# A change to a kernel

A Trainium2 kernel in raw Bass. Each change is traced through the code before it is run; then its result is given, and at the end why.

## The inputs

The reference program's inputs, by name, type and shape:

~~~text
L0_attn_x: float32 [2, 1024, 512]
L0_attn_Wq: float32 [512, 512]
L0_attn_bq: float32 [512]
L0_attn_Bq: float32 [16, 512]
L0_attn_Aq: float32 [512, 16]
L0_attn_Wk: float32 [512, 512]
L0_attn_bk: float32 [512]
L0_attn_Bk: float32 [16, 512]
L0_attn_Ak: float32 [512, 16]
L0_attn_Wv: float32 [512, 512]
L0_attn_bv: float32 [512]
L0_attn_Bv: float32 [16, 512]
L0_attn_Av: float32 [512, 16]
L0_attn_Wo: float32 [512, 512]
L0_attn_bo: float32 [512]
L0_attn_Bo: float32 [16, 512]
L0_attn_Ao: float32 [512, 16]
L0_ffn_Wg: float32 [512, 8]
L0_ffn_W1: float32 [8, 512, 704]
L0_ffn_W3: float32 [8, 512, 704]
L0_ffn_W2: float32 [8, 704, 512]
L0_ffn_sw1: float32 [512, 704]
L0_ffn_sw3: float32 [512, 704]
L0_ffn_sw2: float32 [704, 512]
~~~

## The kernel

This version passes the check below. Parts that the changes do not touch are left out, as marked.

~~~python
from contextlib import ExitStack
import concourse.bass as bass
from concourse import mybir
F32 = mybir.dt.float32
FR = mybir.dt.float32r
BF16 = mybir.dt.bfloat16
U32 = mybir.dt.uint32
ACT = mybir.ActivationFunctionType
ALU = mybir.AluOpType
AX = mybir.AxisListType
P = 128
B, L, D = 2, 1024, 512
T = B * L
NT = T // P
DC = D // P
HEADS = 16
HD = D // HEADS
HG = P // HD
NG = HEADS // HG
RANK = 16
LORA = 8.0 / RANK
SCALE = float(HD) ** -0.5
HALF = 512
KC = L // P
E = 8
CAP = T // E
F = 704
# ... lines 28 to 34 stand in the diff
        self.nc, self.at, self.end = nc, start, end
    def __call__(self, name, shape, dt):
        size = mybir.dt.size(dt)
        for n in shape[1:]:
            size *= n
        t = self.nc.alloc_sbuf_tensor_at(name, shape, dt, offset=self.at)
        self.at += (size + 31) // 32 * 32
        assert self.at <= self.end, (name, self.at, self.end)
        return t
class Chain:
    def __init__(self, eng, sem, base=0):
        self.eng, self.sem, self.base, self.k = eng, sem, base, 0
# ... lines 47 to 50 left out
RING = 4
WORK, SCORE = 3, 2
def smax_uses(ahead, start=0, stop=HG * HALF // P * 2):
    return [("smax", ahead, hh, qt, n) for hh in range(HG) for qt in range(HALF // P) for n in range(2)][start:stop]
EARLY = (12, 12)
EVEN = ("mmlvl mm pm m pm m mp mo "
        "mmqp m e m mm mi vmm i "
        "v m iv mm r v m mm "
        "mi v mn mm vm - v mm")
ODD = ("m vl mo mm lvm m ei mm "
       "pm im pp m mmi pmm q vvv "
       "imm mp m mpp m nrpq v m "
       "mpm m mpm vv mm p mm mqp")
LAST_EVEN = ("m ll m mm m vm mm oe "
             "m mm m m iv - mm v "
# ... lines 66 to 71 left out
HALVES = 4 * NG
SUMS = [6] * (HALVES - 2) + [5, 4]
def adds(n):
    return sum(2 * (k - 1) for k in SUMS[:n])
# ... lines 76 to 83 stand in the diff
        text = LAST_ODD if slot == 3 else LAST_EVEN
    else:
        text = ODD if slot % 2 else EVEN
    return [() if word == "-" else tuple(word) for word in text.split()]
def half_uses(slot, last):
    odd = slot % 2
    uses = smax_uses(1, EARLY[odd]) + ([] if last and slot >= 2 else smax_uses(2, 0, EARLY[1 - odd]))
    order = []
    for work in half_order(slot, last):
        for w in work:
            if w == "m":
                order.append(uses.pop(0))
            elif w == "r":
                order.append(("mrow",))
# ... lines 98 to 104 left out
        self.first = isinstance(g, int) and g == 0 and h == 0
# ... lines 106 to 109 left out
        before = len(PRO_USES) if self.first else n_uses(h + 3, last and h > 0)
        self.before = before
# ... lines 112 to 142 left out
def emit(nc, ctx, x, W, bias, bo, Bm, Am, Wg, W1, W3, W2, sw1, sw3, sw2, out):
    sems = {}
    def sem(name):
        if name not in sems:
            sems[name] = ctx.enter_context(nc.semaphore(name))
        return sems[name]
    bank = [ctx.enter_context(nc.psum_tensor(f"bank{i}", [P, 512], F32))[:] for i in range(8)]
    work, score_bank = bank[0:WORK], bank[WORK:WORK + SCORE]
    pj, ov, dn = bank[5:8]
    wt_d = nc.dram_tensor("wt_d", [4, 2, P, DC, D], F32).ap()
    v_d = nc.dram_tensor("v_d", [T, D], F32).ap()
# ... lines 154 to 157 left out
    x_rows = x.rearrange("b l d -> (b l) d")
# ... lines 159 to 162 left out
    xT = [keep(f"xT{s}", [P, DC, T], FR) for s in ("hi", "lo")]
    ident = keep("ident", [P, P], F32)
    ones32 = keep("ones32", [P, HD], F32)
    zeros = keep("zeros", [P, D // 8], F32)
    region = keep.at
    V_BYTES = KC * P * 4
    att = Arena(nc, region, nc.sbuf_usable_end)
    Qs = [att("Qs0", [P, HG, L], FR)]
    Ks = [att("Ks0", [P, HG, L], FR)]
    plane = [[att(f"plane_{m}{s}", [P, L], FR) for s in ("hi", "lo")] for m in "qk"]
    Wsl = att("Wsl", [P, 2, 2, DC, P], FR)
    V = [att(f"V{i}", [P, KC, P], F32) for i in range(2)]
    small_at = att.at
# ... lines 176 to 178 left out
    mrow = att("mrow", [16, P], FR)
    attn_sb = [att(f"attn_sb{i}", [P, HALF], F32) for i in range(2)]
    att.at += HALF * 4
    overlay = att.at
    Qs.append(att("Qs1", [P, HG, L], FR))
    Ks.append(att("Ks1", [P, HG, L], FR))
    prob = [att(f"prob{i}", [P, HG, HALF], F32) for i in range(RING)]
    sum_at = att.at - RING * HG * HALF * 4
    psum = att("psum", [P, HG, HALF], F32)
# ... lines 188 to 200 stand in the diff
    xr = [early(f"xr{i}", [P, D], F32) for i in range(4)]
    at = [[early(f"at{i}{s}", [P, DC, P], FR) for s in ("hi", "lo")] for i in range(2)]
    bo_bc = early("bo_bc", [P, D], F32)
    early_end = early.at
    w13 = [[early(f"w13_{c}{s}", [P, 2, DC, P], FR) for s in ("hi", "lo")] for c in range(2)]
# ... lines 206 to 209 left out
    mid = Arena(nc, small_at - V_BYTES, overlay)
    raw2 = [mid(f"raw2_{i}", [P, D], F32) for i in range(2)]
    r3 = {n: mid(f"r3_{n}", [P, NT, E], F32) for n in ("lg", "d", "ex", "c", "oh", "s0", "s1", "io")}
    r2 = {n: mid(f"r2_{n}", [P, NT], F32) for n in ("mx", "sm", "gate", "em", "ps", "keep", "flat", "t")}
    tri = mid("tri", [P, P], BF16)
    allone = mid("allone", [P, P], BF16)
    oh_bf = mid("oh_bf", [P, NT, E], BF16)
    sidx = mid("sidx", [P, NT], U32)
# ... lines 218 to 226 left out
    xdi = [late(f"xdi{i}", [P, D], F32) for i in range(2)]
    late_at = late.at
    w13 += [[late(f"w13_{c}{s}", [P, 2 if c < FC - 1 else 1, DC, P], FR) for s in ("hi", "lo")] for c in (4, 5)]
    gate = Arena(nc, late_at, late.at)
    wgp = [gate(f"wgp{s}", [P, DC, P], FR) for s in ("hi", "lo")]
    lgT = gate("lgT", [E, T], F32)
    ffn = Arena(nc, region, early_end)
    w2 = [ffn(f"w2{s}", [P, FC, D], FR) for s in ("hi", "lo")]
    sa = [ffn(f"sa{i}", [P, 512], F32) for i in range(2)]
    hid = [[ffn(f"hid{i}{s}", [P, 512], FR) for s in ("hi", "lo")] for i in range(2)]
    oe_sb = [ffn(f"oe_sb{i}", [P, D], F32) for i in range(2)]
    block = ctx.enter_context(nc.Block())
    def score_at(v, i):
        if v.n == HALVES - 1:
            return (score_bank + work)[i % (SCORE + WORK)]
        return score_bank[i % SCORE]
    def f32(ap):
# ... lines 244 to 249 stand in the diff
        return bass.ds(i * 512 + j * P, P)
    def slot_cols(k, j):
        return slice(k * CAP + j * P, k * CAP + (j + 1) * P)
    def up_cols(wd, c):
        return wd.rearrange("(c p) h -> p c h", p=P)[:, :, c * P:min((c + 1) * P, F)]
    @block.sync
    def _(sp):
# ... lines 257 to 282 stand in the diff
                    sp.dma_start(f32(Wsl[:, m, s]), wt_d[m, s][:, :, bass.ds(c, P)]).then_inc(sem("qk"[m] + "_ld"), 16)
                sp.dma_start(bcol[:, m:m + 1],
                             bias[m][bass.ds(c, P)].rearrange("(p o) -> p o", o=1)).then_inc(sem("qk"[m] + "_ld"), 16)
        def load_v(b, c):
            sp.dma_start(V[b][:], v_rows[:, b * KC:(b + 1) * KC, bass.ds(c, P)]).then_inc(sem(f"v_ld{b}"), 16)
        def stack(b, m, pair):
            dst, parts = ((Qs[b], (0, 1, 0)), (Ks[b], (0, 0, 1)))[m]
            for hh in (2 * pair, 2 * pair + 1):
                for r, s in enumerate(parts):
                    sp.dma_start(f32(dst[32 * r:32 * r + 32, hh, :]),
                                 f32(plane[m][s][32 * hh:32 * hh + 32, :])).then_inc(sem(f"{'qk'[m]}_stack_{pair}"), 16)
        def put_mrow(b, hf, need):
            sp.wait_ge(sem("wk_done"), need)
            for hh in range(HG):
                sp.dma_start(f32(Qs[b][96:97, hh, hf * HALF:(hf + 1) * HALF]),
                             f32(mrow[4 * hh:4 * hh + 4, :])).then_inc(sem("mrow_ld"), 16)
        def next_mrow(v):
            if ("mrow",) in v.uses:
                put_mrow((v.slot + 1) % 4 // 2, 1 - v.hf, value(v.number(v.find(("mrow",)) + 1)))
        def stack_unit(b, k_need, q_need, v=None):
            sp.wait_ge(sem("pj_done"), k_need)
            stack(b, 1, 0)
            sp.wait_ge(sem("pj_done"), q_need)
            stack(b, 0, 0)
            if v is not None:
                next_mrow(v)
            stack(b, 1, 1)
            stack(b, 0, 1)
        for i in range(2):
# ... lines 312 to 330 stand in the diff
                c, need = value((v.g + 1) * P), value(v.projected())
                sp.wait_ge(sem("pj_done"), need)
                load_slot(c)
            if v.last and v.slot == 2:
# ... lines 335 to 337 left out
            if v.last and v.slot == 1:
                sp.wait_ge(sem("zeros"), 1)
                sp.dma_start(xd_d.rearrange("(p n) (a b) -> p (n a) b", p=P, a=8),
                             zeros[:].unsqueeze(1).to_broadcast([P, E * CAP // P * 8, D // 8])).then_inc(sem("xd_zero"), 16)
# ... lines 342 to 344 left out
                    sp.wait_ge(sem(f"at_st{hf}"), 16 * 2 * NG)
                for t in range(4):
                    load_tile(t)
            if not v.first:
# ... lines 349 to 354 stand in the diff
            sp.dma_start(wg_raw[:], Wg.rearrange("(c p) e -> p c e", p=P)).then_inc(sem("wg_ld"), 16)
        def load_tile(t):
            if t >= 4:
                sp.wait_ge(sem("at_lo"), t - 3)
# ... lines 359 to 361 left out
            sp.dma_start(xr[t % 4][:], x_rows[t * P:(t + 1) * P, :]).then_inc(sem(f"xr_ld{t % 4}"), 16)
# ... lines 363 to 416 left out
        sp.wait_ge(sem("gate_put"), 16 * NT)
# ... lines 418 to 428 left out
        for t in range(NT):
            sp.wait_ge(sem("out_rdy"), t + 1)
            sp.dma_start(out_rows[t * P:(t + 1) * P, :], rows[:, t]).then_inc(sem("out_st"), 16)
        sp.wait_ge(sem("out_st"), 16 * NT)
    @block.gpsimd
    def _(po):
        po.memset(ident[:], 0.0).then_inc(sem("blank"), 1)
        po.memset(ones32[:], 1.0).then_inc(sem("const"), 1)
        po.memset(zeros[:], 0.0).then_inc(sem("zeros"), 1)
# ... lines 438 to 467 stand in the diff
            for kc in range(1, SUMS[n]):
                for p in range(2):
                    pr = slice(2 * p, 2 * p + 2)
                    po.wait_ge(sem("exp_done"), n * (HG * KC) + (HG * kc + 2 * p + 2))
                    if kc > 1:
                        po.wait_ge(sem("sum_done"), adds(n) + (2 * (kc - 2) + p + 1))
                    po.tensor_tensor(psum[:, pr], (prob[0] if kc == 1 else psum)[:, pr], prob[kc % RING][:, pr],
                                     ALU.add).then_inc(sem("sum_done"), 1)
# ... lines 476 to 481 left out
        def residual(i):
            for j in range(4):
                po.wait_ge(sem(f"xr_ld{j}"), i * 16 + 16)
                po.tensor_tensor(xr[j][:], xr[j][:], bo_bc[:], ALU.add).then_inc(sem("xb_rdy"), 1)
# ... lines 486 to 493 left out
        po.affine_select(out=tri[:], in_=tri[:], compare_op=ALU.is_ge, fill=0.0, base=0,
                         pattern=[[1, P]], channel_multiplier=-1).then_inc(sem("rt_const"), 1)
# ... lines 496 to 514 left out
        po.wait_ge(sem("acc_done"), NT // 2)
        for i in range(2):
            po.wait_ge(sem(f"oe_st{i}"), 16 * E)
        for t in range(NT):
            po.indirect_dma_start(out=rows[:, t, :], out_offset=None, in_=oe_d,
                                  in_offset=bass.IndirectOffsetOnAxis(ap=sidx[:, t:t + 1], axis=0),
                                  bounds_check=E * CAP - 1, oob_is_err=False,
                                  compute_op=ALU.add).then_inc(sem(f"all_added{t}"), 16)
    @block.tensor
    def _(pe):
        def split3(dst, lhs, rhs):
            for dc in range(DC):
                for k, (a, b) in enumerate(SPLIT):
                    mm = nc.tensor.matmul(dst, lhs(a, dc), rhs(b, dc), start=dc == 0 and k == 0,
                                          stop=dc == DC - 1 and k == 2)
            return mm
        def turn(dst, src):
            for c in range(DC):
                mm = nc.tensor.transpose(dst[:, c * P:(c + 1) * P], src[:, c * P:(c + 1) * P], ident[:])
# ... lines 534 to 584 stand in the diff
                if n is not None:
                    pe.wait_ge(sem("pj_done"), n)
            cols = slice(b * L + ph * HALF, b * L + (ph + 1) * HALF)
            for dc in quarters:
                for k, (a, p) in enumerate(SPLIT):
                    mm = nc.tensor.matmul(pj, Wsl[:, m, a, dc, :], xT[p][:, dc, cols], start=dc == 0 and k == 0,
                                          stop=dc == DC - 1 and k == 2)
            if DC - 1 in quarters:
                mm.then_inc(sem("pj_full"), 1)
        def use(j, kind, slot, nm_need):
            dst = work[j % WORK]
            if kind[0] == "smax":
                _, ahead, hh, qt, part = kind
                b, hf = (slot + ahead) % 4 // 2, (slot + ahead) % 2
                q0 = hf * HALF + qt * P
                mm = nc.tensor.matmul(dst, Qs[b][0:96, hh, q0:q0 + P], Ks[b][0:96, hh, part * 512:part * 512 + 512],
                                      start=True, stop=True)
            else:
# ... lines 603 to 623 stand in the diff
            kc, hh = i // HG, i % HG
            ring = SCORE + WORK if v.n == HALVES - 1 else SCORE
            if i >= ring:
                pe.wait_ge(sem("exp_done"), v.halves(HG * KC, i - ring + 1))
            elif i >= SCORE:
                pe.wait_ge(sem("wk_done"), v.number(0))
            elif not v.first:
                held = max(k for k in range(HG * KC) if k % SCORE == i)
                pe.wait_ge(sem("exp_done"), v.halves(HG * KC, held + 1 - HG * KC))
            nc.tensor.matmul(score_at(v, i), Ks[v.b][0:97, hh, kc * P:(kc + 1) * P],
                             Qs[v.b][0:97, hh, v.hf * HALF:(v.hf + 1) * HALF], start=True,
                             stop=True).then_inc(sem("st_full"), 1)
        def values(v, kc):
# ... lines 637 to 642 left out
            for hh in range(HG):
                mm = nc.tensor.matmul(ov[hh * HD:(hh + 1) * HD, :], V[b][:, kc % KC, hh * HD:(hh + 1) * HD],
                                      prob[kc % RING][:, hh, :], start=kc == 0, stop=kc == -1 or kc == KC - 1)
            mm.then_inc(sem("pv_done"), 1)
        summed = [0] * HALVES
        def sums(n, part):
# ... lines 649 to 651 left out
            for hh in range(HG):
                mm = nc.tensor.matmul(dn[hh * HD:(hh + 1) * HD, :], ones32[:], part[:, hh, :],
                                      start=summed[n] == 1, stop=summed[n] == KC - SUMS[n] + 1)
            return mm
        def late_sum(n, kc):
            pe.wait_ge(sem("exp_done"), n * (HG * KC) + HG * (kc + 1))
            mm = sums(n, prob[kc % RING])
            if summed[n] <= KC - SUMS[n]:
                mm.then_inc(sem("late_done"), 1)
            else:
                mm.then_inc(sem("den_done"), 1)
        def early_sum(n):
            pe.wait_ge(sem("sum_done"), adds(n + 1))
            mm = sums(n, psum)
            if summed[n] == KC - SUMS[n] + 1:
                mm.then_inc(sem("den_done"), 1)
        late = [(n, kc) for n in range(HALVES) for kc in range(SUMS[n], KC)]
# ... lines 669 to 674 stand in the diff
                for w in v.order[i]:
                    if w == "v":
                        if kc >= 0 or not v.first:
                            values(v, kc)
                        kc += 1
                    elif w == "l" and not v.first:
                        late_sum(*late.pop(0))
                    elif w == "e" and not v.first:
                        early_sum(early.pop(0))
                    elif w == "p" and v.proj:
                        (m, ph), quarter = v.proj[piece // DC], piece % DC
                        project_unit(m, ph, (1 + v.b + v.h) % 2, (quarter,), v.projected(ph + 2 * (1 - m) if v.hf else 0),
                                     v.g * 48 + (96 if v.h else 48))
                        piece += 1
                    elif w in "mr":
                        kind = v.uses[j]
                        if kind[0] == "smax" and kind[2] in (0, 2) and kind[3:] == (0, 0):
                            unit = v.g * 192 + ((v.h + kind[1]) // 2 * 96 + 96)
                            pe.wait_ge(sem(f"k_stack_{kind[2] // 2}"), unit)
                            pe.wait_ge(sem(f"q_stack_{kind[2] // 2}"), unit)
                        pe.wait_ge(sem("wk_done"), v.number(v.bank_before(j) + 1))
# ... lines 696 to 701 left out
        pe.wait_ge(sem("wk_done"), Half(NG - 1, 4, True).number(0))
        pe.wait_ge(sem("exp_done"), 4 * NG * HG * KC)
        pe.wait_ge(sem("pj_done"), len(PRO_PROJ) + 4 * (2 * NG - 2))
        pe.wait_ge(sem("wo_ld"), 32)
        def project(i):
            for t in range(4 * i, 4 * i + 4):
# ... lines 708 to 710 left out
                split3(bank[(0, 1, 4)[t % 3]], lambda a, dc: at[t % 2][a][:, dc, :],
                       lambda p, dc: wo[p][:, dc, :]).then_inc(sem("o_full"), 1)
        def turn_x1(i):
            for t in range(4 * i, 4 * i + 4):
# ... lines 715 to 717 left out
                turn(x1_bank(t), rows[:, t]).then_inc(sem("x1_t"), 1)
        def logits(i):
# ... lines 720 to 722 left out
            split3(bank[6 + i % 2], lambda a, dc: wgp[a][:, dc, :],
                   lambda p, dc: xT[p][:, dc, i * 512:(i + 1) * 512]).then_inc(sem("lg_full"), 1)
        def up_half(c, half, width, rhs):
            return split3(bank[2 * (c % 2) + half][:, 0:width], lambda a, dc: w13[c][a][:, half, dc, :], rhs)
        def up(c, q, sets, width, rhs):
            pe.wait_ge(sem("conv13"), sets + (c + 1))
            pe.wait_ge(sem("h_done"), q + (c + 1))
            mm = up_half(c, 0, width, rhs)
            if c < FC - 1:
                mm = up_half(c, 1, width, rhs)
            mm.then_inc(sem("ab_full"), 1)
        def down_tiles(c, tiles):
            p0 = tail(c)
            for i in tiles:
                for k, (a, p) in enumerate(SPLIT):
                    mm = nc.tensor.matmul(bank[4 + i], hid[c % 2][a][p0:P, i * P:(i + 1) * P], w2[p][p0:P, c, :],
# ... lines 739 to 744 left out
        def turn_slots(e, banks):
            for j in range(2):
                pe.wait_ge(sem(f"xd_ld{j}"), e * 16 + 16)
                turn(banks[j], xdi[j]).then_inc(sem("xd_t"), 1)
# ... lines 749 to 757 left out
        pe.wait_ge(sem("y_done"), NT)
# ... lines 759 to 762 left out
        pe.wait_ge(sem("x1_lo"), NT)
        up_half(1, 0, 512, tokens(0))
        pe.wait_ge(sem("lg_ev"), 4)
        for t in range(NT):
            mm = nc.tensor.transpose(bank[6][:, t * E:(t + 1) * E], lgT[:, t * P:(t + 1) * P], ident[0:E, 0:E])
        mm.then_inc(sem("rt_mm"), 1)
# ... lines 769 to 773 left out
        nc.tensor.matmul(bank[7][:, P:2 * P], allone[:], choices, start=True, stop=True).then_inc(sem("rt_mm"), 1)
# ... lines 775 to 797 left out
        def expert(e, k, first=False, last=False):
# ... lines 799 to 815 left out
        expert(0, 0, first=True)
# ... lines 817 to 844 left out
    @block.scalar
    def _(ac):
        ACTV = nc.scalar.activation
        ac.sem_inc(sem("oe_rdy"), 2)
# ... lines 849 to 864 stand in the diff
                turned(i, j, bank[j], ("x_t", 0), "x_hi")
        weights(0)
        turned_x(0)
# ... lines 868 to 875 stand in the diff
            if stack_need is not None:
                for pair in range(HG // 2):
                    ac.wait_ge(sem(f"{'qk'[m]}_stack_{pair}"), stack_need)
            ACTV(plane[m][0][:, ph * HALF:(ph + 1) * HALF], pj, ACT.Identity,
# ... lines 880 to 892 stand in the diff
                if kc >= RING or not v.first:
                    ac.wait_ge(sem("pv_done"), v.halves(KC, kc - RING + 1))
                    n, held = (v.n, kc - RING) if kc >= RING else (v.n - 1, KC - RING + kc)
# ... lines 896 to 899 left out
                for hh in range(HG):
                    i = HG * kc + hh
                    ac.wait_ge(sem("st_full"), v.halves(HG * KC, i + 1))
                    ACTV(prob[kc % RING][:, hh, :], score_at(v, i), ACT.Exp, scale=SCALE).then_inc(sem("exp_done"), 1)
                    for w in v.order[i]:
                        if w == "o" and not v.first:
                            take_ov(v)
                        elif w == "q" and v.proj:
                            m, ph = v.proj[done]
                            plane_hi(m, ph, v.projected(1 + (ph + 2 * (1 - m) if v.hf else 0)), v.g * 48 + (96 if v.h else 48),
                                     v.units(96, 96 * (1 + v.hf)))
                            done += 1
        def take_ov(v):
# ... lines 913 to 915 left out
            ACTV(attn_sb[hf][:], ov, ACT.Copy).then_inc(sem("ov_read"), 1)
        def at_hi(t):
# ... lines 918 to 920 left out
            ACTV(at[t % 2][0][:], at_in[t % 4][:], ACT.Identity).then_inc(sem("at_hi"), 1)
# ... lines 922 to 928 left out
        ACTV(wgp[0][:, :, 0:E], wg_raw[:], ACT.Identity).then_inc(sem("wgp_hi"), 1)
# ... lines 930 to 932 left out
        def take_logits(i):
            ac.wait_ge(sem("lg_full"), i + 1)
            ACTV(lgT[:, i * 512:(i + 1) * 512], bank[6 + i % 2][0:E, :], ACT.Copy).then_inc(sem("lg_ev"), 1)
        def root(k, name):
            ac.wait_ge(sem(name + "_var"), k)
            ACTV(ln_s[:], ln_v[:], ACT.Sqrt).then_inc(sem(name + "_root"), 1)
        def conv(kind, c, sets, need):
            if kind == 13:
# ... lines 941 to 943 left out
                ACTV(w13[c][0][:], raw13[c % 2][:, 0:1 + (c < FC - 1)], ACT.Identity).then_inc(sem("conv13_hi"), 1)
            else:
# ... lines 946 to 948 left out
                ACTV(w2[0][tail(c):P, c], raw2[c % 2][tail(c):P, :], ACT.Identity).then_inc(sem("conv2_hi"), 1)
        def step(c, q, width):
# ... lines 951 to 953 left out
            ACTV(sa[r][p0:P, 0:width], bank[2 * r][0:P - p0, 0:width], ACT.Silu).then_inc(sem("sa_rdy"), 1)
            ac.wait_ge(sem("h_done"), q + (c + 3))
            ac.wait_ge(sem("used2"), q + (c + 1))
            ACTV(hid[r][0][p0:P, 0:width], sa[r][p0:P, 0:width], ACT.Identity).then_inc(sem("hid_hi"), 1)
# ... lines 958 to 968 left out
        def slots_hi(e, k, banks):
            for j in range(2):
                ac.wait_ge(sem("xd_t"), e * 2 + (j + 1))
                ACTV(xT[0][:, :, slot_cols(k, j)], banks[j].rearrange("p (c n) -> p c n", c=DC),
                     ACT.Identity).then_inc(sem("xd_hi"), 1)
# ... lines 974 to 988 left out
        ACTV(r3["ex"][:], r3["d"][:], ACT.Exp).then_inc(sem("rt_ex"), 1)
# ... lines 990 to 995 left out
        def take_oe(after):
            ac.wait_ge(sem("used2"), after * FC + (2 * FC + 2))
            for i in range(2):
                if not (isinstance(after, int) and after == 1):
                    ac.wait_ge(sem(f"oe_st{i}"), after * 16 - 16)
                ACTV(oe_sb[i][:], bank[4 + i], ACT.Copy,
                     scale=gate_sb[:, bass.ds(after * 2 - 2 + i, 1)]).then_inc(sem("oe_rdy"), 1)
        def expert(e, k, first=False, last=False):
# ... lines 1004 to 1007 left out
        expert(0, 0, first=True)
# ... lines 1009 to 1015 left out
        def normalised(start, stop):
            for t in range(start, stop):
                ACTV(rows[:, t], rows[:, t], ACT.Identity, scale=ln2_scale[:, t:t + 1],
                     bias=ln2_shift[:, t:t + 1]).then_inc(sem("out_rdy"), 1)
        def root2(k, start, stop):
            ac.wait_ge(sem("ln2_var"), k)
            ACTV(ln2_s[:, start:stop], ln2_v[:, start:stop], ACT.Sqrt).then_inc(sem("ln2_root"), 1)
# ... lines 1023 to 1030 left out
        root2(2, 12, NT)
        ac.wait_ge(sem("ln2_shift"), 2)
        normalised(12, NT)
    @block.vector
    def _(ve):
        TT, TS, RED = nc.vector.tensor_tensor, nc.vector.tensor_scalar, nc.vector.tensor_reduce
        ve.sem_inc(sem("at_done"), 1)
        ve.sem_inc(sem("h_done"), 2)
        ve.sem_inc(sem("hid_lo"), 2)
        for i in range(2):
            ve.sem_inc(sem(f"at_st{i}"), 16)
        def turned(i, j, src, hi, lo):
# ... lines 1043 to 1076 stand in the diff
            nc.vector.scalar_tensor_tensor(out=plane[m][1][:, part], in0=pj, scalar=bcol[:, m:m + 1],
                                           in1=f32(plane[m][0][:, part]), op0=ALU.add,
                                           op1=ALU.subtract).then_inc(sem("pj_done"), 1)
        def use(kind, j, n, hf, stack_need):
            src = work[j % WORK]
            ve.wait_ge(sem("wk_full"), n)
            if kind[0] == "smax":
                _, ahead, hh, qt, part = kind
                ins = RED(mx[(hf + ahead) % 2][:, 4 * hh + qt, part:part + 1], src, AX.X, ALU.max)
            else:
                if stack_need is not None:
                    ve.wait_ge(sem("mrow_ld"), stack_need)
                ins = nc.vector.tensor_copy(mrow[:], src[0:16, 0:P])
            ins.then_inc(sem("wk_done"), 1)
            if kind == LAST_SMAX:
                ve.wait_ge(sem("wk_done"), n)
# ... lines 1093 to 1104 stand in the diff
                for w in v.order[i]:
                    if w in "mr":
                        use(v.uses[j], j, v.number(j + 1), v.hf, v.halves(64, 64))
                        j += 1
                    elif w == "q" and v.proj:
                        m, ph = v.proj[done]
                        plane_lo(m, ph, v.projected(1 + (ph + 2 * (1 - m) if v.hf else 0)))
                        done += 1
                    elif w == "i" and not v.first:
                        invert(v, quarter, quarter + 1)
                        quarter += 1
                    elif w == "n" and not v.first:
                        norm_out(v)
        def invert(v, start, stop):
            if start == 0:
                ve.wait_ge(sem("den_done"), v.halves(1))
            for q in range(start, stop):
                part = dn[:, q * P:(q + 1) * P]
                nc.vector.reciprocal(part, part).then_inc(sem("rden"), 1)
        def norm_out(v):
# ... lines 1125 to 1127 left out
            TT(attn_sb[hf][:], attn_sb[hf][:], dn, ALU.mult).then_inc(sem("at_done"), 1)
        def at_rest(t):
            ve.wait_ge(sem("at_hi"), t + 1)
            TT(at[t % 2][1][:], at_in[t % 4][:], f32(at[t % 2][0][:]), ALU.subtract).then_inc(sem("at_lo"), 1)
# ... lines 1132 to 1138 left out
        TT(wgp[1][:, :, 0:E], wg_raw[:], f32(wgp[0][:, :, 0:E]), ALU.subtract).then_inc(sem("wgp_lo"), 1)
        def row(t):
            return rows[:, bass.ds(t, 1), :].rearrange("p o d -> p (o d)")
        def variances(link, name):
# ... lines 1143 to 1145 left out
            TS(ln_v[:], mv[:, :, 1], EPS, None, ALU.add).then_inc(sem(name + "_var"), 1)
# ... lines 1147 to 1153 left out
        def tiles(i, link):
            for j in range(4):
# ... lines 1156 to 1158 left out
                TT(rows[:, t], bank[(0, 1, 4)[t % 3]], xr[j][:], ALU.add).then_inc(sem("y_done"), 1)
# ... lines 1160 to 1166 left out
        def conv(kind, c, sets):
            if kind == 13:
                ve.wait_ge(sem("conv13_hi"), sets * FC + (c + 1))
                TT(w13[c][1][:], raw13[c % 2][:, 0:1 + (c < FC - 1)], f32(w13[c][0][:]), ALU.subtract).then_inc(sem("conv13"), 1)
            else:
                ve.wait_ge(sem("conv2_hi"), sets * FC + (c + 1))
                p0 = tail(c)
                TT(w2[1][p0:P, c], raw2[c % 2][p0:P, :], f32(w2[0][p0:P, c]), ALU.subtract).then_inc(sem("conv2"), 1)
        def step(c, q, width):
# ... lines 1176 to 1178 left out
            TT(sa[r][p0:P, 0:width], gated[p0:P, 0:width], sa[r][p0:P, 0:width], ALU.mult).then_inc(sem("h_done"), 1)
            ve.wait_ge(sem("hid_hi"), q + (c + 1))
            TT(hid[r][1][p0:P, 0:width], sa[r][p0:P, 0:width], f32(hid[r][0][p0:P, 0:width]),
               ALU.subtract).then_inc(sem("hid_lo"), 1)
        link = Chain(ve, sem("ln1_chain"))
        for i in range(4):
# ... lines 1185 to 1189 left out
            for j in range(4):
                t = 4 * i + j
                TS(rows[:, t], rows[:, t], mv[:, j, 0:1], ln_r[:, j:j + 1], ALU.subtract, ALU.mult).then_inc(sem("x1_rdy"), 1)
# ... lines 1193 to 1202 left out
        nc.vector.tensor_copy(r3["lg"][:], by_t(bank[6])).then_inc(sem("lg_read"), 1)
        ve.wait_ge(sem("lg_read"), 1)
        link(RED(r2["mx"][:], r3["lg"][:], AX.X, ALU.max))
        TT(r3["d"][:], r3["lg"][:], over_e(r2["mx"]), ALU.subtract).then_inc(sem("rt_d"), 1)
# ... lines 1207 to 1224 left out
        TT(r3["c"][:], by_t(bank[7]), r3[a][:], ALU.add).then_inc(sem("pos_rdy"), 1)
# ... lines 1226 to 1234 left out
        def slots_lo(e, k, banks):
            for j in range(2):
                ve.wait_ge(sem("xd_hi"), e * 2 + (j + 1))
                part = slot_cols(k, j)
                TT(xT[1][:, :, part], banks[j].rearrange("p (c n) -> p c n", c=DC), f32(xT[0][:, :, part]),
                   ALU.subtract).then_inc(sem("xd_lo"), 1)
# ... lines 1241 to 1249 left out
        def add_shared(i, q):
            ve.wait_ge(sem("used2"), q + (FC + 2))
            ve.wait_ge(sem(f"scat{i}"), 16 * 4)
            for j in range(4):
# ... lines 1254 to 1256 left out
                TT(rows[:, t], bank[4 + j], rows[:, t], ALU.add).then_inc(sem("acc_done"), 1)
# ... lines 1258 to 1281 left out
        def variances2(start, stop):
# ... lines 1283 to 1285 left out
            TS(ln2_v[:, start:stop], mv2[:, start:stop, 1], EPS, None, ALU.add).then_inc(sem("ln2_var"), 1)
        def scales2(k, start, stop):
            r, tt, v, scale = (x[:, start:stop] for x in (ln2_r, ln2_t, ln2_v, ln2_scale))
# ... lines 1289 to 1294 left out
            nc.vector.scalar_tensor_tensor(out=ln2_shift[:, start:stop], in0=mv2[:, start:stop, 0], scalar=-1.0, in1=scale,
                                           op0=ALU.mult, op1=ALU.mult).then_inc(sem("ln2_shift"), 1)
# ... lines 1297 to 1304 left out
        for t in range(12, NT):
# ... lines 1306 to 1308 left out
            TT(rows[:, t], bank[t - 8], rows[:, t], ALU.add).then_inc(sem("acc_done"), 1)
# ... lines 1310 to 1338 left out
~~~

## The check

Each version is built for the chip and then run in the instruction-level simulator with its race detector on. The run must end, and the outputs must be finite and agree with the reference within bounds. A version can fail by a data race, a semaphore race, a deadlock, NaN or inf, wrong values, a read of memory that it has not written, or a refusal by the build. The simulator fills memory that was never written with NaN and refuses most reads of bytes that still belong to an earlier tile.

## Change 1, to the kernel above

~~~diff
--- before.py
+++ after.py
@@ -28,7 +28,8 @@
 FC = 6
 FTAIL = F - 5 * P
 EPS = 1e-5
-W_ORDER = (2, 0, 1, 3)
+W_ORDER = (0, 1, 2, 3)
+RSTACK = 80
 SPLIT = ((0, 0), (0, 1), (1, 0))
 class Arena:
     def __init__(self, nc, start, end):
@@ -76,8 +77,10 @@
 def lates(n):
     return sum(KC - k for k in SUMS[:n])
 LAST_SMAX = smax_uses(1)[-1]
-PRO_USES = smax_uses(1) + [("mrow",)] + smax_uses(2, 0, EARLY[0])
-PRO_PLACE = [10, 18, 26]
+PRO_USES = smax_uses(1) + smax_uses(2, 0, 4) + [("mrow",)] + smax_uses(2, 4, EARLY[0])
+PRO_ORDER = ("vvvv a vm vm vm vm a vm vm vm vm a vm vm vm vm a wm pm pm pm pm s vm "
+             "vmq vm vm a wm vm s vm vm vm a pm pm pm pm wm vm sq vm vm vm a wm r "
+             "s vm vm vm vm a pm pm pm pm q")
 PRO_PROJ = [(1, 0), (1, 1), (0, 0), (0, 1), (1, 0), (1, 1), (0, 0)]
 def half_order(slot, last):
     if last and slot >= 2:
@@ -188,13 +191,17 @@
     stp = Arena(nc, overlay, att.at)
     w_raw = [stp(f"w_raw{i}", [P, DC, D], F32) for i in range(2)]
     xin = [stp(f"xin{i}", [P, D], F32) for i in range(4)]
+    fresh = Arena(nc, small_at - V_BYTES * 2, small_at)
+    xin += [fresh(f"xin{i}", [P, D], F32) for i in range(4, 8)]
     w_stage = [[stp(f"w_stage{i}{s}", [P, D], FR) for s in ("hi", "lo")] for i in range(2)]
     wv = [stp(f"wv{s}", [P, DC, D], FR) for s in ("hi", "lo")]
     bv_bc = stp("bv_bc", [P, D], F32)
     v_sb = [stp(f"v_sb{i}", [P, D], F32) for i in range(2)]
-    lora_a = stp("lora_a", [P, 4, DC, RANK], F32)
-    lora_b = stp("lora_b", [P, D], F32)
-    lora_at = stp("lora_at", [P, D], F32)
+    bs = stp("bs", [P, 4, D], FR)
+    as_ = stp("as_", [P, 4, D], FR)
+    raw = Arena(nc, region, small_at)
+    lora_a = raw("lora_a", [P, 4, DC, RANK], F32)
+    lora_b = raw("lora_b", [P, 4, D], F32)
     early = Arena(nc, region, small_at - V_BYTES)
     wo = [early(f"wo{s}", [P, DC, D], FR) for s in ("hi", "lo")]
     at_in = [early(f"at_in{i}", [P, DC, P], F32) for i in range(4)]
@@ -244,6 +251,8 @@
         return ap.bitcast(F32)
     def w_bank(k):
         return bank[(4 if k < 3 * DC else WORK) + k % 2]
+    def staged(n, dc):
+        return (n if n < 2 else n - 1) * DC + dc
     def x1_bank(t):
         return bank[(2, 3)[t % 2]] if t < NT - 4 else bank[(4, 5)[t % 2]]
     def cols(i, j):
@@ -257,26 +266,31 @@
         def value(e):
             return e if isinstance(e, int) else sp.snap(e)
         for m in range(4):
-            sp.dma_start(lora_b[32 * m:32 * m + RANK, :], Bm[m]).then_inc(sem("lora_ld"), 16)
             sp.dma_start(lora_a[:, m], Am[m].rearrange("(c p) r -> p c r", p=P)).then_inc(sem("lora_ld"), 16)
+        def load_b(m):
+            for r in range(0, RSTACK, RANK):
+                sp.dma_start(lora_b[r:r + RANK, m], Bm[m]).then_inc(sem("b_ld_first" if m == 0 else "b_ld"), 16)
         def load_w(n):
             if n >= 2:
                 sp.wait_ge(sem("w_mm"), DC * (n - 1))
             sp.dma_start(w_raw[n % 2][:], W[W_ORDER[n]].rearrange("(c p) d -> p c d", p=P)).then_inc(sem(f"w_ld{n % 2}"), 16)
         def load_x(i):
-            for j in range(4):
-                if i:
-                    sp.wait_ge(sem("x_t"), 4 * i + j - 3)
-                sp.dma_start(xin[j][:], x_rows[(4 * i + j) * P:(4 * i + j + 1) * P, :]).then_inc(sem(f"x_ld{j}"), 16)
+            for t in range(4 * i, 4 * i + 4):
+                if t >= 8:
+                    sp.wait_ge(sem("x_t"), t - 7)
+                sp.dma_start(xin[t % 8][:], x_rows[t * P:(t + 1) * P, :]).then_inc(sem(f"x_ld{t % 8}"), 16)
         load_w(0)
+        load_b(0)
         load_x(0)
+        for m in range(1, 4):
+            load_b(m)
         load_w(1)
-        sp.dma_start(bv_bc[:], bias[2].rearrange("(o d) -> o d", o=1).to_broadcast([P, D])).then_inc(sem("bv_ld"), 16)
         load_x(1)
         load_w(2)
+        sp.dma_start(bv_bc[:], bias[2].rearrange("(o d) -> o d", o=1).to_broadcast([P, D])).then_inc(sem("bv_ld"), 16)
+        load_w(3)
         load_x(2)
         load_x(3)
-        load_w(3)
         def load_slot(c):
             for m in (1, 0):
                 for s in range(2):
@@ -312,19 +326,20 @@
             for s in range(2):
                 sp.wait_ge(sem(f"w_st{i}_{s}"), 16 * 4)
         load_slot(0)
-        stack_unit(0, 3, 4)
+        stack_unit(0, 2, 4)
         for i in range(2):
-            sp.wait_ge(sem(f"v_st{i}"), 16 * NT // 2)
+            sp.wait_ge(sem(f"v_st{i}"), 16 * NT // 4)
+        sp.wait_ge(sem("x_t"), NT)
         load_v(0, 0)
         put_mrow(0, 0, PRO_USES.index(("mrow",)) + 1)
-        for i in range(2):
-            for s in range(2):
-                sp.wait_ge(sem(f"w_st{i}_{s}"), 16 * 6)
         def half(v):
             if v.proj and v.slot % 2 == 0:
                 stack_unit(1 - v.b, value(v.projected()), value(v.projected(1)), v)
                 c, used = value(v.g * P + (v.h // 4 * P + v.b * P)), value(v.halves(KC))
-                if not v.first:
+                if v.first:
+                    for i in range(2):
+                        sp.wait_ge(sem(f"v_st{i}"), 16 * NT // 2)
+                else:
                     sp.wait_ge(sem("pv_done"), used)
                 load_v(1 - v.b, c)
             elif v.proj and v.slot == 1:
@@ -349,6 +364,9 @@
                 store(v)
         def load_wo(v):
             sp.wait_ge(sem("st_full"), v.halves(HG * KC))
+            for i in range(2):
+                for s in range(2):
+                    sp.wait_ge(sem(f"w_st{i}_{s}"), 16 * 6)
             for s in range(2):
                 sp.dma_start(f32(wo[s][:]), wt_d[3, s]).then_inc(sem("wo_ld"), 16)
             sp.dma_start(bo_bc[:], bo.rearrange("(o d) -> o d", o=1).to_broadcast([P, D])).then_inc(sem("bo_ld"), 16)
@@ -438,30 +456,36 @@
         po.wait_ge(sem("blank"), 1)
         po.affine_select(out=ident[:], in_=ident[:], compare_op=ALU.not_equal, fill=1.0, base=0,
                          pattern=[[-1, P]], channel_multiplier=1).then_inc(sem("const"), 1)
-        def store_w(n):
-            m = W_ORDER[n]
+        def store_w(n, dc):
+            k = staged(n, dc)
+            po.wait_ge(sem("w_lo"), n * DC + dc + 1)
+            for s in range(2):
+                po.dma_start(wt_d[W_ORDER[n], s][:, dc, :], f32(w_stage[k % 2][s][:])).then_inc(sem(f"w_st{k % 2}_{s}"), 16)
+        def store_v(t):
+            po.wait_ge(sem("v_done"), t + 1)
+            po.dma_start(v_d[t * P:(t + 1) * P, :], v_sb[t % 2][:]).then_inc(sem(f"v_st{t % 2}"), 16)
+        po.wait_ge(sem("const"), 2)
+        po.memset(f32(as_[0:RSTACK]), 0.0).then_inc(sem("as_zero"), 1)
+        po.wait_ge(sem("as_zero"), 1)
+        po.memset(f32(Ks[0][96:97, :, :]), 1.0).then_inc(sem("ks_ones"), 1)
+        for n in range(2):
             for dc in range(DC):
-                k = (n - 1) * DC + dc
-                po.wait_ge(sem("w_lo"), k + DC + 1)
-                for s in range(2):
-                    po.dma_start(wt_d[m, s][:, dc, :], f32(w_stage[k % 2][s][:])).then_inc(sem(f"w_st{k % 2}_{s}"), 16)
-        def store_v(i):
-            for t in range(4 * i, 4 * i + 4):
-                po.wait_ge(sem("v_done"), t + 1)
-                po.dma_start(v_d[t * P:(t + 1) * P, :], v_sb[t % 2][:]).then_inc(sem(f"v_st{t % 2}"), 16)
-        store_w(1)
-        store_v(0)
-        store_w(2)
-        for i in range(1, 4):
-            store_v(i)
-        store_w(3)
+                store_w(n, dc)
+        for t in range(2 * DC):
+            store_v(t)
+        t, dc = 2 * DC, 0
+        for w in "".join(PRO_ORDER.split()):
+            if w == "a":
+                store_v(t)
+                t += 1
+            elif w == "s":
+                store_w(3, dc)
+                dc += 1
         for i in range(2):
             for s in range(2):
                 po.wait_ge(sem(f"w_st{i}_{s}"), 16 * 6)
-            po.wait_ge(sem(f"v_st{i}"), 16 * NT // 2)
-        po.wait_ge(sem("x_lo"), NT)
-        for i in range(2):
-            po.memset(f32(Ks[i][96:97, :, :]), 1.0).then_inc(sem("ks_ones"), 1)
+        po.memset(f32(Ks[1][96:97, :, :]), 1.0).then_inc(sem("ks_ones"), 1)
+        po.wait_ge(sem("ks_ones"), 2)
         def sums(n):
             if n:
                 po.wait_ge(sem("den_done"), n)
@@ -534,51 +558,53 @@
             return mm
         pe.sem_inc(sem("used2"), 2)
         pe.wait_ge(sem("const"), 2)
-        pe.wait_ge(sem("lora_ld"), 16 * 8)
+        pe.wait_ge(sem("lora_ld"), 16 * 4)
         for n, m in enumerate(W_ORDER):
             for oc in range(DC):
                 mm = nc.tensor.transpose(bank[n][0:RANK, oc * P:(oc + 1) * P], lora_a[:, m, oc, :], ident[:])
             mm.then_inc(sem("a_t"), 1)
         def weights(n, start=0, stop=DC):
             m = W_ORDER[n]
-            pe.wait_ge(sem("a_ev"), n + 1)
+            pe.wait_ge(sem("a_lo"), n + 1)
+            pe.wait_ge(sem("b_lo"), 1 if n == 0 else 2)
             pe.wait_ge(sem(f"w_ld{n % 2}"), 16 * (n // 2 + 1))
             for dc in range(start, stop):
                 k = n * DC + dc
                 dst = w_bank(k)
                 if k >= 2:
                     pe.wait_ge(sem("w_lo"), k - 1)
-                nc.tensor.matmul(dst, lora_b[32 * m:32 * m + RANK, dc * P:(dc + 1) * P],
-                                 lora_at[32 * m:32 * m + RANK, :], start=True, stop=False)
                 for oc in range(DC):
-                    mm = nc.tensor.matmul(dst[:, oc * P:(oc + 1) * P], w_raw[n % 2][:, oc, dc * P:(dc + 1) * P],
-                                          ident[:], start=False, stop=oc == DC - 1)
+                    nc.tensor.matmul(dst[:, oc * P:(oc + 1) * P], w_raw[n % 2][:, oc, dc * P:(dc + 1) * P],
+                                     ident[:], start=oc == 0, stop=False, is_transpose=True)
+                mm = nc.tensor.matmul(dst, bs[0:RSTACK, m, dc * P:(dc + 1) * P], as_[0:RSTACK, m, :],
+                                      start=False, stop=True)
                 mm.then_inc(sem("w_mm"), 1)
         def turn_x(i):
-            for j in range(4):
-                pe.wait_ge(sem(f"x_ld{j}"), i * 16 + 16)
-                if i:
-                    pe.wait_ge(sem("x_lo"), i * 4 + (j - 3))
-                turn(bank[j], xin[j]).then_inc(sem("x_t"), 1)
-        def make_v(i):
-            pe.wait_ge(sem("w_lo"), DC)
             for t in range(4 * i, 4 * i + 4):
+                pe.wait_ge(sem(f"x_ld{t % 8}"), t // 8 * 16 + 16)
+                if t >= 4:
+                    pe.wait_ge(sem("x_lo"), t - 3)
+                turn(bank[t % 4], xin[t % 8]).then_inc(sem("x_t"), 1)
+        def make_v(t, quarters=range(DC)):
+            if 0 in quarters:
+                pe.wait_ge(sem("w_lo"), 3 * DC)
                 pe.wait_ge(sem("x_lo"), t + 1)
                 if t >= 2:
                     pe.wait_ge(sem("v_done"), t - 1)
-                split3(bank[6 + t % 2], lambda a, dc: xT[a][:, dc, t * P:(t + 1) * P],
-                       lambda p, dc: wv[p][:, dc, :]).then_inc(sem("v_mm"), 1)
+            for dc in quarters:
+                for k, (a, p) in enumerate(SPLIT):
+                    mm = nc.tensor.matmul(bank[6 + t % 2], xT[a][:, dc, t * P:(t + 1) * P], wv[p][:, dc, :],
+                                          start=dc == 0 and k == 0, stop=dc == DC - 1 and k == 2)
+            if DC - 1 in quarters:
+                mm.then_inc(sem("v_mm"), 1)
+        pe.wait_ge(sem("a_lo"), 4)
         weights(0)
-        pe.wait_ge(sem("a_ev"), 4)
         turn_x(0)
         weights(1)
-        make_v(0)
         turn_x(1)
         weights(2)
-        make_v(1)
-        for i in (2, 3):
-            turn_x(i)
-            make_v(i)
+        for t in range(4):
+            make_v(t)
         def project_unit(m, ph, b, quarters, n, ld_need):
             if 0 in quarters:
                 pe.wait_ge(sem("qk"[m] + "_ld"), ld_need)
@@ -603,21 +629,34 @@
                 pe.wait_ge(sem("nm_rdy"), nm_need)
                 mm = nc.tensor.transpose(dst[0:16, 0:P], nm[:], ident[:])
             mm.then_inc(sem("wk_full"), 1)
-        pe.wait_ge(sem("x_lo"), NT)
         for n, (m, ph) in enumerate(PRO_PROJ[:4]):
             project_unit(m, ph, 0, range(DC), n or None, 48)
-            weights(3, n, n + 1)
-        for n, kind in enumerate(PRO_USES):
-            if kind[0] == "smax" and kind[1] == 1 and kind[2] in (0, 2) and kind[3:] == (0, 0):
-                pe.wait_ge(sem(f"k_stack_{kind[2] // 2}"), 96)
-                pe.wait_ge(sem(f"q_stack_{kind[2] // 2}"), 96)
-            if n >= WORK:
-                pe.wait_ge(sem("wk_done"), n - WORK + 1)
-            use(n, kind, 3, 1)
-            if n in PRO_PLACE:
-                i = 4 + PRO_PLACE.index(n)
-                project_unit(*PRO_PROJ[i], 1, range(DC), i, 48)
-        pe.wait_ge(sem("ks_ones"), 2)
+            make_v(4 + n)
+        turn_x(2)
+        turn_x(3)
+        pe.wait_ge(sem("x_lo"), NT)
+        n, piece, part, dc = 0, 0, 0, 0
+        for w in "".join(PRO_ORDER.split()):
+            if w in "mr":
+                kind = PRO_USES[n]
+                if kind[0] == "smax" and kind[1] == 1 and kind[2] in (0, 2) and kind[3:] == (0, 0):
+                    pe.wait_ge(sem(f"k_stack_{kind[2] // 2}"), 96)
+                    pe.wait_ge(sem(f"q_stack_{kind[2] // 2}"), 96)
+                if n >= WORK:
+                    pe.wait_ge(sem("wk_done"), n - WORK + 1)
+                use(n, kind, 3, 1)
+                n += 1
+            elif w == "v":
+                make_v(2 * DC + part // DC, (part % DC,))
+                part += 1
+            elif w == "p":
+                i = 4 + piece // DC
+                project_unit(*PRO_PROJ[i], 1, (piece % DC,), i, 48)
+                piece += 1
+            elif w == "w":
+                weights(3, dc, dc + 1)
+                dc += 1
+        pe.wait_ge(sem("ks_ones"), 1)
         pe.wait_ge(sem("w_lo"), 4 * DC)
         pe.wait_ge(sem("v_done"), NT)
         def score(v, i):
@@ -669,6 +708,8 @@
         early = list(range(HALVES))
         def half(v):
             pe.wait_ge(sem("mrow_ld"), v.halves(64, 64))
+            if v.n == 2:
+                pe.wait_ge(sem("ks_ones"), 2)
             j, piece, kc = 0, 0, -1
             for i in range(HG * KC):
                 score(v, i)
@@ -849,16 +890,26 @@
         def turned(i, j, src, full, done):
             ac.wait_ge(sem(full[0]), i * 4 + (j + 1 + full[1]))
             ACTV(xT[0][:, :, cols(i, j)], src.rearrange("p (c n) -> p c n", c=DC), ACT.Identity).then_inc(sem(done), 1)
-        for n, m in enumerate(W_ORDER):
+        def split_a(n):
+            m = W_ORDER[n]
             ac.wait_ge(sem("a_t"), n + 1)
-            ACTV(lora_at[32 * m:32 * m + RANK, :], bank[n][0:RANK, :], ACT.Copy, scale=LORA).then_inc(sem("a_ev"), 1)
+            for r in (0, 32):
+                ACTV(as_[r:r + RANK, m], bank[n][0:RANK, :], ACT.Copy, scale=LORA).then_inc(sem("a_ev"), 1)
+        ac.wait_ge(sem("as_zero"), 1)
+        split_a(0)
+        ac.wait_ge(sem("b_ld_first"), 16 * 5)
+        ACTV(bs[0:RSTACK, 0], lora_b[0:RSTACK, 0], ACT.Identity).then_inc(sem("b_hi"), 1)
+        for n in range(1, 4):
+            split_a(n)
+        ac.wait_ge(sem("b_ld"), 16 * 15)
+        ACTV(bs[0:RSTACK, 1:4], lora_b[0:RSTACK, 1:4], ACT.Identity).then_inc(sem("b_hi"), 1)
         def weights(n, start=0, stop=DC):
             for dc in range(start, stop):
-                k = n * DC + dc
+                k, at = n * DC + dc, staged(n, dc)
                 ac.wait_ge(sem("w_mm"), k + 1)
-                if k >= DC + 2:
-                    ac.wait_ge(sem(f"w_st{k % 2}_0"), 16 * ((k - DC) // 2))
-                ACTV(wv[0][:, dc, :] if n == 0 else w_stage[k % 2][0][:], w_bank(k),
+                if n != 2 and at >= 2:
+                    ac.wait_ge(sem(f"w_st{at % 2}_0"), 16 * (at // 2))
+                ACTV(wv[0][:, dc, :] if n == 2 else w_stage[at % 2][0][:], w_bank(k),
                      ACT.Identity).then_inc(sem("w_hi"), 1)
         def turned_x(i):
             for j in range(4):
@@ -868,8 +919,6 @@
         weights(1)
         turned_x(1)
         weights(2)
-        turned_x(2)
-        turned_x(3)
         def plane_hi(m, ph, n, slot_need, stack_need):
             ac.wait_ge(sem("pj_full"), n)
             ac.wait_ge(sem("qk"[m] + "_ld"), slot_need)
@@ -880,13 +929,20 @@
                  bias=bcol[:, m:m + 1]).then_inc(sem("pl_hi"), 1)
         for n, (m, ph) in enumerate(PRO_PROJ[:4]):
             plane_hi(m, ph, n + 1, 48, None)
-            weights(3, n, n + 1)
+        turned_x(2)
+        turned_x(3)
+        i, dc = 4, 0
+        for w in "".join(PRO_ORDER.split()):
+            if w == "q":
+                plane_hi(*PRO_PROJ[i], i + 1, 48, 96)
+                i += 1
+            elif w == "s":
+                weights(3, dc, dc + 1)
+                dc += 1
         for i in range(2):
             for s in range(2):
                 ac.wait_ge(sem(f"w_st{i}_{s}"), 16 * 6)
             ac.wait_ge(sem(f"v_st{i}"), 16 * NT // 2)
-        for n, (m, ph) in enumerate(PRO_PROJ[4:]):
-            plane_hi(m, ph, n + 5, 48, 96)
         def half(v):
             done = 0
             for kc in range(KC):
@@ -1043,34 +1099,44 @@
             ve.wait_ge(sem(hi), i * 4 + (j + 1))
             TT(xT[1][:, :, cols(i, j)], src.rearrange("p (c n) -> p c n", c=DC), f32(xT[0][:, :, cols(i, j)]),
                ALU.subtract).then_inc(sem(lo), 1)
+        def split_a(n):
+            m = W_ORDER[n]
+            ve.wait_ge(sem("a_ev"), 2 * n + 2)
+            nc.vector.scalar_tensor_tensor(out=as_[64:64 + RANK, m], in0=bank[n][0:RANK, :], scalar=LORA,
+                                           in1=f32(as_[0:RANK, m]), op0=ALU.mult, op1=ALU.subtract).then_inc(sem("a_lo"), 1)
+        def split_b(k, ms):
+            ve.wait_ge(sem("b_hi"), k + 1)
+            TT(bs[32:32 + RANK, ms], lora_b[32:32 + RANK, ms], f32(bs[32:32 + RANK, ms]),
+               ALU.subtract).then_inc(sem("b_lo"), 1)
+        split_a(0)
+        split_b(0, slice(0, 1))
+        for n in range(1, 4):
+            split_a(n)
+        split_b(1, slice(1, 4))
         def weights(n, start=0, stop=DC):
             for dc in range(start, stop):
-                k = n * DC + dc
-                hi, lo = (wv[s][:, dc, :] if n == 0 else w_stage[k % 2][s][:] for s in range(2))
+                k, at = n * DC + dc, staged(n, dc)
+                hi, lo = (wv[s][:, dc, :] if n == 2 else w_stage[at % 2][s][:] for s in range(2))
                 ve.wait_ge(sem("w_hi"), k + 1)
-                if k >= DC + 2:
-                    ve.wait_ge(sem(f"w_st{k % 2}_1"), 16 * ((k - DC) // 2))
+                if n != 2 and at >= 2:
+                    ve.wait_ge(sem(f"w_st{at % 2}_1"), 16 * (at // 2))
                 TT(lo, w_bank(k), f32(hi), ALU.subtract).then_inc(sem("w_lo"), 1)
         def turned_x(i):
             for j in range(4):
                 turned(i, j, bank[j], "x_hi", "x_lo")
-        def make_v(i):
-            for t in range(4 * i, 4 * i + 4):
-                ve.wait_ge(sem("v_mm"), t + 1)
-                if t >= 2:
-                    ve.wait_ge(sem(f"v_st{t % 2}"), 16 * (t // 2))
-                TT(v_sb[t % 2][:], bank[6 + t % 2], bv_bc[:], ALU.add).then_inc(sem("v_done"), 1)
+        def make_v(t):
+            ve.wait_ge(sem("v_mm"), t + 1)
+            if t >= 2:
+                ve.wait_ge(sem(f"v_st{t % 2}"), 16 * (t // 2))
+            TT(v_sb[t % 2][:], bank[6 + t % 2], bv_bc[:], ALU.add).then_inc(sem("v_done"), 1)
         weights(0)
         turned_x(0)
         weights(1)
-        ve.wait_ge(sem("bv_ld"), 16)
-        make_v(0)
         turned_x(1)
         weights(2)
-        make_v(1)
-        for i in (2, 3):
-            turned_x(i)
-            make_v(i)
+        ve.wait_ge(sem("bv_ld"), 16)
+        for t in range(4):
+            make_v(t)
         def plane_lo(m, ph, n):
             part = slice(ph * HALF, (ph + 1) * HALF)
             ve.wait_ge(sem("pl_hi"), n)
@@ -1093,12 +1159,23 @@
                 RED(nm[:], mx[1 - hf][:], AX.X, ALU.max, negate=True).then_inc(sem("nm_rdy"), 1)
         for n, (m, ph) in enumerate(PRO_PROJ[:4]):
             plane_lo(m, ph, n + 1)
-            weights(3, n, n + 1)
-        for n, kind in enumerate(PRO_USES):
-            use(kind, n, n + 1, 1, None)
-            if n - 1 in PRO_PLACE:
-                i = 4 + PRO_PLACE.index(n - 1)
+            make_v(4 + n)
+        turned_x(2)
+        turned_x(3)
+        n, i, t, dc = 0, 4, 2 * DC, 0
+        for w in "".join(PRO_ORDER.split()):
+            if w in "mr":
+                use(PRO_USES[n], n, n + 1, 1, None)
+                n += 1
+            elif w == "a":
+                make_v(t)
+                t += 1
+            elif w == "q":
                 plane_lo(*PRO_PROJ[i], i + 1)
+                i += 1
+            elif w == "s":
+                weights(3, dc, dc + 1)
+                dc += 1
         def half(v):
             j, done, quarter = 0, 0, 0
             for i in range(HG * KC):
~~~

### Trace

1. Hunks in order.
- Constants: `W_ORDER` becomes (0,1,2,3), `RSTACK` 80; `PRO_ORDER` replaces `PRO_PLACE`; the mrow entry of `PRO_USES` moves.
- SBUF: `xin` 4..7 over `V`; `bs`, `as_` in `stp`; `lora_a`, `lora_b` over `Qs0`.
- sync: loads reordered, `b_ld_first`/`b_ld` new, waits on `w_st` moved into `load_wo`, `v_st` split 64/128, `x_t` wait added.
- gpsimd: `as_zero`, an early `Ks[0]` ones memset, stores in `PRO_ORDER`.
- tensor: `is_transpose` weights plus one stacked LoRA matmul; the prologue interleaved.
- scalar, vector: `split_a`, `split_b`, the same interleave.

2. Counts in `PRO_ORDER`. v: 4+12 in the first four groups, then four groups of 4, so 32 = 8 tiles × 4 quarters. a: 8, each after its fourth v. w and s: 4 each, every s after its w. p: 12 = 3 units; q: 3. m before r: 12 `vm`, `wm`, 4 `pm`, then 19 more = 36; after r, 8. `PRO_USES` is 32+4+1+8 = 45, mrow at index 36. The strings and lists agree, and the length is still 45 (32+1+12 before), so `before` holds.

3. Does `stp` still fit? Bytes: w_raw 16384, xin 8192, w_stage 8192, wv 16384, bv_bc 2048, v_sb 4096, bs 8192, as_ 8192 = 71680. Overlay: Qs1 16384, Ks1 16384, prob 32768, psum 8192 = 73728. It fits with 2048 left. `fresh`: 4 × 2048 = 8192, exactly two V buffers. `raw`: 1024 + 8192 = 9216, inside Qs0's 16384.

4. LoRA contents. `lora_b` gets rows 0,16,32,48,64 each of 16, so 0..79 are all written. `bs[0:80]` is the high part, then rows 32..47 become the low part. `as_` rows 0:80 are zeroed, then 0..15 and 32..47 get hi, 64..79 lo. Products: hi·hi, lo·hi, hi·lo, and zero on rows 16..31 and 48..63. No row is unwritten. ACT waits `as_zero`; DVE's write waits `a_ev` 2n+2, which follows it. TT's two SBUF inputs both start at partition 32; `split_a`'s inputs start at 0, one of them in PSUM. These are legal.

5. PSUM accumulation: does the stacked matmul add onto the transposes? `start=oc == 0` clears the whole bank's bits; pieces 1..3 find clear bits and overwrite. The Trainium skill's PSUM page says a transpose of 1- or 2-byte elements does not accumulate, and that an fp32 transpose does set the bits. `w_raw` and `ident` are F32, so `bs`×`as_` with `start=False` adds on all 512 columns. Whether the builder takes `is_transpose` inside an open group is not shown; nothing printed forbids it.

6. Banks. LoRA transposes use banks 0..3; `pe.wait_ge(sem("a_lo"), 4)` precedes `turn_x(0)`. Weights 0..2 use 4,5; `pj` (5) is first written after `make_v` waited `w_lo` 12. Weights 3 uses banks 3,4 (k=12: bank 3), after `x_lo` NT. Scores on 3,4 follow `w_lo` 16. `make_v` uses 6,7, released by `v_done` NT before `half`. No collision.

7. Does `project_unit(1,1)` (columns 512..1023) see tiles 4..7? The old `x_lo` NT wait now comes later, and before that projection `make_v(4)` waits only `x_lo` 5. However `make_v(0)` waits `w_lo` 12, and DVE runs `turned_x(1)` before `weights(2)`; the skill calls VectorE's queue strict FIFO, and the counted increments rest on in-order completion. `x_lo` 8 thus precedes `w_lo` 12. Covered indirectly.

8. `xin` 4..7 in V. Load t≥8 waits `x_t` t−7, the transpose of tile t−8. `load_v(0,0)` follows `sp.wait_ge(sem("x_t"), NT)`. V[0] needs tiles 0..7: `v_st` 64 each is four stores per parity, and store t+2 cannot issue before store t lands, since DVE waits `v_st`. V[1] loads after 128.

9. Qs0 over `lora_*`: stacking waits `pj_done` 2 and 4, which follow PE's `b_lo` 2 and `a_lo` 4. The early `Ks[0]` row starts at region+16384, above 9216. Closed.

10. Ks1 over xin 0..3 and `w_stage`: sync lost its wait on `w_st` 96 before the first half. Is it a race? Pair 0 of Ks1 writes heads 0,1, bytes 0..8191 of Ks1, which are exactly xin 0..3, free by `x_t` NT. Pair 1 lies over `w_stage`, and is issued only after the second `pj_done` wait, `v.projected(1)`. Its helper is unprinted, but EVEN holds four p and one q, so the eighth unit is finished in the first half; ACT's `plane_hi` for it stands after `ac.wait_ge(sem(f"w_st{i}_{s}"), 16 * 6)`. The stores are done. Qs1 over `w_raw`: `weights(3)` reads finish before DVE's last s, and so before that `pj_done`.

11. `Ks[1]` ones row: gpsimd waits all `w_st` 96, behind `w_lo` 16, which PE reaches after `x_lo` NT. Tensor waits `ks_ones` 2 at `v.n == 2`, the first half with b=1. `v.n` is an int there. Max tests read only rows 0:96.

12. Deadlock over the interleave. Stores: `at` = staged index; `at=10` waits `w_st` 80, met by store 8 after the first s. k=14 waits `w_lo` 13, the first s. Projection 5 waits `pj_done` 5: the first q precedes the second p group; the second q precedes the third. `make_v(t)` waits `v_done` t−1, an earlier a. `load_x(3)` waits at most `x_t` 8, supplied by `turn_x(1)`, so `load_slot(0)` is reached before PE needs it. `load_w(3)` waits `w_mm` 8, before `weights(2)` finishes. No cycle.

13. Prob and psum over `wv`, `v_sb`, `bs`, `as_`: ACT waits `v_st` 128, and its first Exp waits `st_full`, issued by PE after `w_lo` 16 and `v_done` NT. `load_wo` now waits `w_st` 96 itself, before reading `wt_d[3]`.

14. No fault is established. The riskiest new access is pair 1 of Ks1 over `w_stage`, closed by ACT's `w_st` wait ahead of the eighth projection; the least certain point is the `is_transpose` accumulation. A pass is expected.

Verdict before the run: it passes the check (chance of passing: 77 in 100).

### Result

The version passed the check. It also gave the right result on a Trainium2 chip.

## Why change 1 passed

A near version failed with a data race:

~~~text
RaceCondition: Serialization hazard (Pool instruction with Q7 core 6 writing SBUF partitions 96-111 then Pool instruction with Q7 core 0 writing SBUF partitions 96-111): the earlier instruction is Pool instruction #10 and engine Pool is only synchronized with Pool instructions through #5 when the current instruction issues; two Q7 cores both reading, or both writing, the same 16 SBUF partitions at the same time can corrupt data and hang the Pool engine (seen on trn2 hardware). Make the Pool engine wait for the earlier instruction's completion before it issues the current one.
Earlier instruction:
[cut]
~~~

From that version to this one:

~~~diff
--- before.py
+++ after.py
@@ -452,5 +452,4 @@
     def _(po):
         po.memset(ident[:], 0.0).then_inc(sem("blank"), 1)
-        po.memset(f32(as_[0:RSTACK]), 0.0).then_inc(sem("as_zero"), 1)
         po.memset(ones32[:], 1.0).then_inc(sem("const"), 1)
         po.memset(zeros[:], 0.0).then_inc(sem("zeros"), 1)
@@ -466,4 +465,7 @@
             po.wait_ge(sem("v_done"), t + 1)
             po.dma_start(v_d[t * P:(t + 1) * P, :], v_sb[t % 2][:]).then_inc(sem(f"v_st{t % 2}"), 16)
+        po.wait_ge(sem("const"), 2)
+        po.memset(f32(as_[0:RSTACK]), 0.0).then_inc(sem("as_zero"), 1)
+        po.wait_ge(sem("as_zero"), 1)
         po.memset(f32(Ks[0][96:97, :, :]), 1.0).then_inc(sem("ks_ones"), 1)
         for n in range(2):
@@ -484,4 +486,5 @@
                 po.wait_ge(sem(f"w_st{i}_{s}"), 16 * 6)
         po.memset(f32(Ks[1][96:97, :, :]), 1.0).then_inc(sem("ks_ones"), 1)
+        po.wait_ge(sem("ks_ones"), 2)
         def sums(n):
             if n:
~~~

The place most easily broken is the early `po.memset(f32(Ks[0][96:97, :, :]), 1.0)`. Its operand starts at partition 96, so Q7 core 0 writes there. A Pool instruction from partition 0 over 128 partitions uses core 6 for 96-111.

The deciding rule comes from the message: two cores writing the same 16 partitions need a completion wait between them. The Trainium skill's GPSIMD page agrees that consecutive Pool instructions are no barrier between cores.

In the near version the memset followed the start-0 writes with no such wait. Instruction #10 is likely the `po.affine_select(out=ident[:]...` and the current instruction likely this memset. This version inserts `po.wait_ge(sem("const"), 2)`, which needs the `ones32` memset and the `affine_select` complete. The `zeros` memset is issued before the latter, so each core finishes it first.

The second guard, `po.wait_ge(sem("ks_ones"), 2)`, covers the reverse order: the `Ks[1]` memset before `psum` sums. Its absence alone was not run.

In the old kernel both memsets sat behind `w_st` and `x_lo` waits, reached only after PE's `const` wait. PE's `ks_ones` 2 came before any score, ordering the sums. The change lowers that to 1 until `v.n == 2`.

The trace in hindsight. The forecast held through steps 10 to 13, which order buffer reuse and counts, but the Pool core hazard was never examined. Step 11 placed the `Ks[1]` memset behind `w_st` 96 and looked only at its readers; neither it nor step 9 asked which Q7 core writes partition 96, nor what the added Pool neighbours do. Step 14 therefore named a different access as riskiest. The pass settles step 5's doubt that the builder takes `is_transpose` inside an open group, and the chip's right result supports the accumulation. Steps 10 and 11 leaned on unprinted helpers: `v.projected`, and which half has b=1.

To carry over. When a Pool memset with a non-zero start partition is moved next to Pool instructions starting at partition 0, count the Q7 cores from each operand's start and find a completion wait on both sides of it, including waits that another engine used to supply.
